# Stacked attention layers with group and layer norm over eight batches

A Trainium2 kernel in raw Bass, and a series of changes to it. Each change is traced through the code, then its result is given.

The kernel runs eight batches through attention layers 0 to 2, called `front`, and layer 3 with its closing normalisation, called `back`. After `alone(front(0), FRONT_SLOTS)`, each pass of the loop over `b` merges `front(b + 1)` with `back(b)`, and `alone(back(B - 1), BACK_SLOTS)` ends the work. Every engine is written as two generators of 67 and 83 slots, and `by_turns` steps them in the one order held in `TURNS`, so all engines meet the slots in the same sequence. The tensor engine forms projections, scores and weighted sums in PSUM, the scalar engine takes exponentials and copies, the vector and GpSimd engines do maxima, sums and residuals, and the sync queue moves data. Within the batches, engines are ordered only by semaphores, whose targets are `b * per_batch + n`.

## The inputs

The reference program's inputs, by name, type and shape:

~~~text
x: float32 [8, 256, 32, 32]
L0_conv_concepts: float32 [128, 32]
L0_conv_w_theta: float32 [32, 256]
L0_conv_w_phi: float32 [32, 256]
L0_conv_w_g: float32 [32, 256]
L0_conv_w_o: float32 [256, 32]
L0_conv_gamma_sa: float32 []
L0_conv_gamma_moca: float32 []
L1_conv_Wq: float32 [32, 256]
L1_conv_bq: float32 [32]
L1_conv_Wk: float32 [32, 256]
L1_conv_bk: float32 [32]
L1_conv_Wv: float32 [256, 256]
L1_conv_bv: float32 [256]
L1_conv_gamma: float32 [1]
L2_conv_gn_w: float32 [256]
L2_conv_gn_b: float32 [256]
L2_conv_qkv_w: float32 [768, 256]
L2_conv_qkv_b: float32 [768]
L2_conv_proj_w: float32 [256, 256]
L2_conv_proj_b: float32 [256]
L3_conv_gn_gamma: float32 [256]
L3_conv_gn_beta: float32 [256]
L3_conv_wq: float32 [256, 256]
L3_conv_bq: float32 [256]
L3_conv_wk: float32 [256, 256]
L3_conv_bk: float32 [256]
L3_conv_wv: float32 [256, 256]
L3_conv_bv: float32 [256]
L3_conv_wo: float32 [256, 256]
L3_conv_bo: float32 [256]
L3_conv_ln_gamma: float32 [256]
L3_conv_ln_beta: float32 [256]
~~~

## The kernel

This version passes the check below. Parts that the changes do not touch are left out, as marked.

~~~python
from contextlib import ExitStack
import concourse.bass as bass
from concourse import mybir
F32 = mybir.dt.float32
F32R = mybir.dt.float32r
ALU = mybir.AluOpType
ACT = mybir.ActivationFunctionType
AX = mybir.AxisListType
B = 8
C = 256
T = 1024
P = 128
CH = C // P
IC, IW = 2, 512
NT = T // P
L = 32
HEADS = C // L
QUAD = P // L
STACK = 3 * L
ROW = STACK
EPS = 1e-5
GROUP = C // 32
W_COLS = {}
# ... lines 24 to 28 left out
W_TOTAL = _at
V_COLS = {}
_at = 0
for _name, _n in (("gn_w2", 2), ("gn_b2", 2), ("bq2", 2), ("bk2", 2), ("bo2", 2), ("gn_w3", 2), ("gn_b3", 2),
                  ("bq3", 2), ("bk3", 2), ("bo3", 2), ("ln_w", 2), ("ln_b", 2), ("bq1", 1), ("bk1", 1),
                  ("gamma_sa", 1), ("gamma_moca", 1), ("gamma1", 1)):
    V_COLS[_name] = slice(_at, _at + _n)
    _at += _n
V_TOTAL = _at
MAX_SLOTS = NT // 2
STEPS = NT
CHUNK_SLOTS = STEPS // IC + 2
FRONT_SLOTS = (2 + MAX_SLOTS + 1 + STEPS + 7) + (3 + MAX_SLOTS + 1 + IC * CHUNK_SLOTS) \
    + (3 + 4 + MAX_SLOTS + 1 + IC * CHUNK_SLOTS + 1)
STEPS3 = IC * NT
HEAD_SLOTS = QUAD * MAX_SLOTS + 2 + STEPS3 + 2
BACK_SLOTS = 3 + 3 + 1 + CH * HEAD_SLOTS + 4
LEAD = 5
def turns():
    order, front = [], 0
    for back in range(BACK_SLOTS):
        order.append(False)
        while back >= LEAD and front * (BACK_SLOTS - LEAD) < (back + 1 - LEAD) * FRONT_SLOTS:
            order.append(True)
            front += 1
    assert front == FRONT_SLOTS
    return order
TURNS = turns()
def by_turns(front, back):
    for of_front in TURNS:
        next(front if of_front else back)
def alone(side, slots):
    for _ in range(slots):
        next(side)
class Signal:
    def __init__(self, sem, per_batch):
        self.sem, self.per_batch = sem, per_batch
    def at(self, b, n):
        return b * self.per_batch + n
def attention_layers(nc, x, weights, vectors, value_biases, small, concepts, constants, lat_dram, out):
    with ExitStack() as ctx:
        def sb(name, shape, dt=F32):
            return ctx.enter_context(nc.sbuf_tensor(name, shape, dt))
        def signal(name, per_batch=1):
            return Signal(ctx.enter_context(nc.semaphore(name)), per_batch)
        ps = ctx.enter_context(nc.psum_tensor("ps", [P, 8, IW], F32))
# ... lines 75 to 176 left out
        inverse = {n: signal(f"l{n}_inverse", c) for n, c in ((1, IC), (2, IC), (3, IC * CH))}
        taken = signal("l3_taken", IC * CH)
        normed = {n: signal(f"l{n}_normed", 4) for n in (1, 2, 3)}
        l1_res = signal("l1_res", 4)
        l2_proj = signal("l2_proj", 4)
        l2_res = signal("l2_res", 4)
        gn = {n: {s: signal(f"gn{n}_{s}", c) for s, c in
                  (("chan", 2), ("mean_ps", 1), ("mean", 1), ("dev", 1), ("dev_sq", 1), ("var", 1), ("var_ps", 1),
                   ("std", 1), ("inv", 1), ("scale", 1), ("ms", 1), ("bias", 1), ("h", 2))} for n in (2, 3)}
        xd_copied = signal("xd_copied", 16)
        stacked = [signal(f"stacked{u}", 16 * 6 * QUAD) for u in range(CH)]
        l3_proj = signal("l3_proj", 4)
        l3_y = signal("l3_y", 4)
        l3_sq = signal("l3_sq", 4)
        l3_var = signal("l3_var", IC)
        l3_std = signal("l3_std", IC)
        l3_rstd = signal("l3_rstd", IC)
        l3_n = signal("l3_n", 4)
        l3_g = signal("l3_g", 4)
# ... lines 196 to 198 left out
        def bf32(ap):
            return ap.bitcast(F32)
        def cols(i):
            return slice(i * IW, (i + 1) * IW)
        def tile(i):
            return slice(i * P, (i + 1) * P)
        def vcol(name, n=0):
            a = V_COLS[name].start + n
            return vec[:, a:a + 1]
        def wcol(name, kt, a, n):
            s = W_COLS[name].start + a
            return w[:, kt, s:s + n]
        block = ctx.enter_context(nc.Block())
        @block.sync
        def _(sp):
            sp.dma_start(w[:], weights.rearrange("(h p) n -> p h n", p=P)).then_inc(loaded.sem, 16)
            sp.dma_start(vec[:], vectors).then_inc(loaded.sem, 16)
            sp.dma_start(vbias[:], value_biases).then_inc(loaded.sem, 16)
            sp.dma_start(wo_con[:], small).then_inc(loaded.sem, 16)
            sp.dma_start(con1[:, 0:L], concepts).then_inc(loaded.sem, 16)
            sp.dma_start(cst[:], constants).then_inc(loaded.sem, 16)
            def latents(b, n):
                sp.wait_ge(l0_lat.sem, l0_lat.at(b, n + 1))
                sp.dma_start(lat_dram.rearrange("(i p) c -> p i c", p=P), lat).then_inc(l0_lat_out.sem, 16)
                sp.wait_ge(l0_lat_out.sem, l0_lat_out.at(b, 16 * (n + 1)))
                sp.dma_start(lat_r, lat_dram.rearrange("(l r) c -> l (r c)", l=L)).then_inc(l0_lat_in.sem, 16)
            def front(b):
                sp.dma_start(x_in[:], x_v[b]).then_inc(x_loaded.sem, 16)
                yield
                for _ in range(1 + MAX_SLOTS + 1 + STEPS):
                    yield
                latents(b, 0)
                yield
                for _ in range(4):
                    yield
                latents(b, 1)
                yield
                for _ in range(FRONT_SLOTS - (2 + MAX_SLOTS + 1 + STEPS + 6)):
                    yield
            def stacks(b, u):
                if u:
                    sp.wait_ge(scored[3].sem, scored[3].at(b, 2 * STEPS3))
                for done, src, dst, rows in ((q_hi, 0, qs, (0, 2)), (q_lo, 1, qs, (1,)),
                                             (k_hi, 2, ks, (0, 1)), (k_lo, 3, ks, (2,))):
                    if u == 0:
                        sp.wait_ge(done[3].sem, done[3].at(b, IC))
                    for r in rows:
                        for g in range(QUAD):
                            sp.dma_start(bf32(dst[L * r:L * r + L, g, :]),
                                         bf32(part[L * g:L * g + L, src, :])).then_inc(stacked[u].sem, 16)
            def back(b):
                sp.wait_ge(l2_res.sem, l2_res.at(b, 4))
                sp.dma_start(xd[:], xm[:]).then_inc(xd_copied.sem, 16)
                for _ in range(3):
                    yield
                stacks(b, 0)
                yield
                for _ in range(3 + HEAD_SLOTS - 2):
                    yield
                stacks(b, 1)
                yield
                for _ in range(1 + HEAD_SLOTS + 2):
                    yield
                for ic in range(IC):
                    for ch in range(CH):
                        sp.wait_ge(l3_out.sem, l3_out.at(b, CH * ic + ch + 1))
                        sp.dma_start(out_v[b, :, ch, cols(ic)], y[:, ch, cols(ic)]).then_inc(stored.sem, 16)
                    yield
            alone(front(0), FRONT_SLOTS)
            with sp.Fori(0, B - 1) as b:
                by_turns(front(b + 1), back(b))
            alone(back(B - 1), BACK_SLOTS)
            sp.wait_ge(stored.sem, stored.at(B, 1))
        @block.gpsimd
        def _(pool):
            pool.memset(ones[:], 1.0).then_inc(setup_pool.sem, 1)
            pool.memset(ones_over_c[:], 1.0 / C).then_inc(setup_pool.sem, 1)
            pool.memset(con1[:, L:L + 1], 1.0).then_inc(setup_pool.sem, 1)
            pool.memset(vg[:, :, L:L + 1], 1.0).then_inc(setup_pool.sem, 1)
            pool.memset(eps[:], EPS).then_inc(setup_pool.sem, 1)
            pool.memset(nmx["back"][:], 0.0).then_inc(stored.sem, 1)
            pool.memset(bf32(ones_over_p[:]), 1.0 / P).then_inc(setup_pool.sem, 1)
            def sums(b, n):
                for ic in range(IC):
                    for jg in range(4):
                        s = 4 * ic + jg
                        if jg:
                            pool.wait_ge(exped[n].sem, exped[n].at(b, s + 1))
                            if jg == 1 and ic:
                                pool.wait_ge(total[n].sem, total[n].at(b, ic))
                            if jg > 1:
                                pool.wait_ge(summed[n].sem, summed[n].at(b, 3 * ic + jg - 1))
                            pool.tensor_tensor(acc[:], pr[:, (s - 1) % 2, :, :] if jg == 1 else acc[:],
                                               pr[:, s % 2, :, :], ALU.add).then_inc(summed[n].sem, 1)
                        yield
                    pool.wait_ge(summed[n].sem, summed[n].at(b, 3 * (ic + 1)))
                    pool.tensor_tensor(acc[:, 0, :], acc[:, 0, :], acc[:, 1, :], ALU.add).then_inc(folded[n].sem, 1)
                    yield
                    yield
            def front(b):
                for _ in range(2 + MAX_SLOTS + 1 + STEPS + 7):
                    yield
                for _ in range(3 + MAX_SLOTS + 1):
                    yield
                yield from sums(b, 1)
                for _ in range(7 + MAX_SLOTS + 1):
                    yield
                yield from sums(b, 2)
                yield
            def back(b):
                for _ in range(3 + 3):
                    yield
                for u in range(CH):
                    for _ in range(QUAD * MAX_SLOTS + 2 + (u == 0)):
                        yield
                    for s in range(STEPS3):
                        ic, j = divmod(s, NT)
                        if j:
                            n = IC * u + ic
                            pool.wait_ge(exped[3].sem, exped[3].at(b, 2 * (STEPS3 * u + s) + 2))
                            if j == 1 and n:
                                pool.wait_ge(total[3].sem, total[3].at(b, n))
                            if j > 1:
                                pool.wait_ge(summed_pool.sem, summed_pool.at(b, (NT - 1) * n + j - 1))
                            pool.tensor_tensor(accb[:, 2:4, :], prb[:, (s - 1) % 2, 2:4, :] if j == 1 else
                                               accb[:, 2:4, :], prb[:, s % 2, 2:4, :], ALU.add)\
                                .then_inc(summed_pool.sem, 1)
                        yield
                    yield
                    yield
                for _ in range(4):
                    yield
            alone(front(0), FRONT_SLOTS)
            with pool.Fori(0, B - 1) as b:
                by_turns(front(b + 1), back(b))
            alone(back(B - 1), BACK_SLOTS)
        @block.tensor
        def _(pe):
            pe.wait_ge(loaded.sem, 16 * 6)
            pe.wait_ge(setup_pool.sem, 6)
            for ch in range(CH):
                mm = pe.matmul(ps[:, 0, 0:1], ones_over_c[:], vcol("bo3", ch), start=ch == 0, stop=ch == CH - 1)
            mm.then_inc(setup_pe.sem, 1)
            pe.wait_ge(setup_dve.sem, 12)
            def project(bank, name, src, m0, m, ic):
                for kt in range(CH):
                    mm = pe.matmul(ps[0:m, bank, :], wcol(name, kt, m0, m), src[:, kt, cols(ic)],
                                   start=kt == 0, stop=kt == CH - 1)
                return mm
# ... lines 348 to 354 left out
            def max_tile(b, n, count, queries, keys, it, bank):
                if count >= 2:
                    pe.wait_ge(max_sb[n].sem, max_sb[n].at(b, count - 1))
                for jc in range(IC):
                    mm = pe.matmul(ps[:, bank + jc, :], queries[0:STACK, tile(it)], keys[0:STACK, cols(jc)],
                                   start=True, stop=True)
                mm.then_inc(max_ps[n].sem, 1)
# ... lines 362 to 367 left out
            def stacked_scores(bank, queries, keys, jt, ic):
                return pe.matmul(ps[:, bank, :], keys[0:ROW + 1, tile(jt)], queries[0:ROW + 1, cols(ic)],
                                 start=True, stop=True)
# ... lines 371 to 384 left out
            def scores01(b, n, s):
                ic, jg = divmod(s, 4)
                if s == 0:
                    pe.wait_ge(shift_sb[n].sem, shift_sb[n].at(b, 1))
                else:
                    pe.wait_ge(exped[n].sem, exped[n].at(b, s))
                for j in range(2):
                    mm = stacked_scores(j, qs01, ks01, 2 * jg + j, ic)
                mm.then_inc(scored[n].sem, 1)
            def layer0(b):
                pe.wait_ge(x_loaded.sem, x_loaded.at(b, 16))
                def values0():
                    pe.wait_ge(qk_lo[0].sem, qk_lo[0].at(b, 1))
                    for jt in range(NT):
                        for kt in range(CH):
                            mm = pe.matmul(ps[:, 0, jt * L:(jt + 1) * L], x_in[:, kt, tile(jt)],
                                           wcol("g", kt, 0, L), start=kt == 0, stop=kt == CH - 1)
                    mm.then_inc(l0_g.sem, 1)
                    yield
                    pe.wait_ge(l0_v.sem, l0_v.at(b, 1))
                    pe.wait_ge(qk_lo[0].sem, qk_lo[0].at(b, 2))
                yield from stacks_and_maxima(b, 0, ("theta", "phi"), x_in, values0())
                def weigh(s):
                    ic, jg = divmod(s, 4)
                    pe.wait_ge(exped[0].sem, exped[0].at(b, s + 1))
                    for j in range(2):
                        for nt in range(4):
                            n = 4 * ic + nt
                            mm = pe.matmul(ps[:, 2, n * (L + 1):(n + 1) * (L + 1)], pr[:, s % 2, j, tile(nt)],
                                           vg[:, 2 * jg + j, :], start=s == 0 and j == 0 and nt == 0,
                                           stop=jg == 3 and j == 1, skip_group_check=True)
                    mm.then_inc(weighed[0].sem, 1)
                def times_wo(n):
                    pe.wait_ge(l0_lat_in.sem, l0_lat_in.at(b, 16 * (n + 1)))
                    for k in range(4):
                        ic, ch = divmod(k, CH)
                        pe.matmul(ps[:, k, :], wo_con[:, tile(ch)], lat_r[:, cols(ic)],
                                  start=True, stop=True).then_inc(l0_wo.sem, 1)
                for s in range(STEPS):
                    scores01(b, 0, s)
# ... lines 425 to 454 left out
                yield
            def chunks(b, n, scores):
                for ic in range(IC):
                    def weigh(jg):
# ... lines 459 to 462 left out
                        for j in range(2):
                            jt = 2 * jg + j
                            for ch in range(CH):
                                mm = pe.matmul(ps[:, 2 + ch, :], v[:, jt, tile(ch)], pr[:, s % 2, j, :],
                                               start=jt == 0, stop=jt == NT - 1)
                        mm.then_inc(weighed[n].sem, 1)
                    for jg in range(4):
                        if jg == 0 and ic:
# ... lines 471 to 477 left out
                    pe.wait_ge(folded[n].sem, folded[n].at(b, ic + 1))
                    pe.matmul(ps[:, 0, :], ones[:], acc[:, 0, :], start=True, stop=True).then_inc(total[n].sem, 1)
                    yield
            def values_slots(b, n, name, src, bank, free):
                for half in range(2):
                    free(half)
                    values(name, src, bank + 2 * half, half).then_inc(v_ps[n].sem, 1)
                    yield
                pe.wait_ge(v_sb[n].sem, v_sb[n].at(b, 2))
            def layer1(b):
                pe.wait_ge(l0_res.sem, l0_res.at(b, 8))
                yield from stacks_and_maxima(
                    b, 1, ("q1", "k1"), xm,
                    values_slots(b, 1, "v1", xm, 0, lambda half: pe.wait_ge(qk_lo[1].sem, qk_lo[1].at(b, half + 1))))
                yield from chunks(b, 1, lambda s: scores01(b, 1, s))
            def group_norm(b, n, bank):
                g = small_sb[n]
                pe.wait_ge(gn[n]["chan"].sem, gn[n]["chan"].at(b, CH))
                pe.matmul(ps[:, bank, 0:CH], group_avg, g["mv"][:, :, 0], start=True, stop=True)\
                    .then_inc(gn[n]["mean_ps"].sem, 1)
                yield
                pe.wait_ge(gn[n]["var"].sem, gn[n]["var"].at(b, 1))
                pe.matmul(ps[:, bank + 1, 0:CH], group_avg, g["var"][:], start=True, stop=True)\
                    .then_inc(gn[n]["var_ps"].sem, 1)
                yield
                yield
                pe.wait_ge(gn[n]["h"].sem, gn[n]["h"].at(b, CH))
            def layer2(b):
                yield from group_norm(b, 2, 0)
                for name, sig in (("q2", q_ps[2]), ("k2", k_ps[2])):
                    for k in range(4):
                        blk, ic = divmod(k, IC)
                        if name == "k2":
                            pe.wait_ge(q_lo[2].sem, q_lo[2].at(b, k + 1))
                        project(k, name, h, P * blk, P, ic).then_inc(sig.sem, 1)
                    yield
                yield from values_slots(b, 2, "v2", h, 0,
                                        lambda half: pe.wait_ge(k_lo[2].sem, k_lo[2].at(b, 2 * (half + 1))))
                for it in range(NT):
                    if it >= 2:
                        pe.wait_ge(max_sb[2].sem, max_sb[2].at(b, it - 1))
                    for jc in range(IC):
                        for kt in range(CH):
                            mm = pe.matmul(ps[:, 2 * (it % 2) + jc, :], qh2[:, kt, tile(it)], kh2[:, kt, cols(jc)],
                                           start=kt == 0, stop=kt == CH - 1)
                    mm.then_inc(max_ps[2].sem, 1)
                    if it % 2:
                        yield
                pe.wait_ge(max_r[2].sem, max_r[2].at(b, 1))
                shift_rows(2, "front", 0, 0)
                yield
                def scores(s):
                    ic, jg = divmod(s, 4)
                    if s == 0:
                        pe.wait_ge(shift_sb[2].sem, shift_sb[2].at(b, 1))
                    else:
                        pe.wait_ge(exped[2].sem, exped[2].at(b, s))
                    for j in range(2):
                        keys = tile(2 * jg + j)
                        pe.matmul(ps[:, j, :], ones_over_p[:], shift[:, cols(ic)], start=True, stop=False)
                        for kt in range(CH):
                            for kpart, qpart in ((kh2, qh2), (kh2, ql2), (kl2, qh2)):
                                mm = pe.matmul(ps[:, j, :], kpart[:, kt, keys], qpart[:, kt, cols(ic)],
                                               start=False, stop=kt == CH - 1 and kpart is kl2)
                    mm.then_inc(scored[2].sem, 1)
                yield from chunks(b, 2, scores)
                pe.wait_ge(normed[2].sem, normed[2].at(b, 4))
                for k in range(4):
                    ic, ch = divmod(k, CH)
                    project(k, "o2", h, P * ch, P, ic).then_inc(l2_proj.sem, 1)
                yield
            def front(b):
                yield from layer0(b)
                yield from layer1(b)
                yield from layer2(b)
            def back(b):
                yield from group_norm(b, 3, back0)
                def queries_and_keys(blk):
                    for base, name, sig in ((0, "q3", q_ps[3]), (2, "k3", k_ps[3])):
                        for ic in range(IC):
                            project(back0 + base + ic, name, hb, P * blk, P, ic).then_inc(sig.sem, 1)
                queries_and_keys(0)
                yield
                for half in range(2):
                    done = (q_lo, k_lo)[half][3]
                    pe.wait_ge(done.sem, done.at(b, IC))
                    values("v3", hb, back0 + 2 * half, half).then_inc(v_ps[3].sem, 1)
                    yield
                pe.wait_ge(v_sb[3].sem, v_sb[3].at(b, 2))
                for u in range(CH):
                    pe.wait_ge(stacked[u].sem, stacked[u].at(b, 16 * 6 * QUAD))
                    for k in range(QUAD * NT):
                        g, it = divmod(k, NT)
                        if u and k == 1:
                            pe.wait_ge(taken.sem, taken.at(b, IC * u))
                            pe.wait_ge(inverse[3].sem, inverse[3].at(b, IC * u))
                        max_tile(b, 3, QUAD * NT * u + k, qs[:, g, :], ks[:, g, :], it, back0 + 2 * (k % 2))
                        if k % 2:
                            yield
                    pe.wait_ge(max_r[3].sem, max_r[3].at(b, u + 1))
                    if u == 0:
                        queries_and_keys(1)
                        yield
                        pe.wait_ge(q_lo[3].sem, q_lo[3].at(b, 2 * IC))
                        pe.wait_ge(k_lo[3].sem, k_lo[3].at(b, 2 * IC))
                    for g in range(QUAD):
                        if g >= 2:
                            pe.wait_ge(shift_sb[3].sem, shift_sb[3].at(b, QUAD * u + g - 1))
                        shift_rows(3, "back", g, back0 + 2 * (g % 2))
                        if g % 2:
                            yield
                    pe.wait_ge(shift_sb[3].sem, shift_sb[3].at(b, QUAD * (u + 1)))
                    def scores(s, pair):
                        ic, jt = divmod(s, NT)
                        n = 2 * (STEPS3 * u + s) + pair
# ... lines 593 to 598 left out
                    def weigh(s):
# ... lines 600 to 602 left out
                        if jt == 0 and n:
                            pe.wait_ge(taken.sem, taken.at(b, n // NT))
                        for g in range(QUAD):
                            mm = pe.matmul(ps[L * g:L * g + L, back0 + 2, :],
                                           vb[:, jt, L * (QUAD * u + g):L * (QUAD * u + g + 1)],
                                           prb[:, s % 2, g, :], start=jt == 0, stop=jt == NT - 1,
                                           tile_position=(0, L * g))
                        mm.then_inc(weighed[3].sem, 1)
                    def sum_weights(ic):
                        n = IC * u + ic
                        pe.wait_ge(summed_dve.sem, summed_dve.at(b, (NT - 1) * (n + 1)))
                        pe.wait_ge(summed_pool.sem, summed_pool.at(b, (NT - 1) * (n + 1)))
                        if n:
                            pe.wait_ge(inverse[3].sem, inverse[3].at(b, n))
                        for g in range(QUAD):
                            mm = pe.matmul(ps[L * g:L * g + L, back0 + 3, :], ones[:, 0:L], accb[:, g, :],
                                           start=True, stop=True, tile_position=(0, L * g))
                        mm.then_inc(total[3].sem, 1)
                    for s in range(STEPS3):
                        scores(s, 0)
# ... lines 623 to 640 left out
                        mm = pe.matmul(ps[:, back0 + 2 * ic, :], ones_over_c[:], sq[:, ch, cols(ic)],
                                       start=ch == 0, stop=ch == CH - 1)
                    mm.then_inc(l3_var.sem, 1)
                    if ic == 0:
                        yield
                pe.wait_ge(l3_std.sem, l3_std.at(b, IC))
                yield
            alone(front(0), FRONT_SLOTS)
            with pe.Fori(0, B - 1) as b:
                by_turns(front(b + 1), back(b))
            alone(back(B - 1), BACK_SLOTS)
        @block.scalar
        def _(act):
            act.wait_ge(loaded.sem, 16 * 6)
            act.wait_ge(setup_pool.sem, 6)
            act.wait_ge(setup_dve.sem, 12)
            def idle(n):
                for _ in range(n):
                    yield
# ... lines 660 to 669 left out
            def shift_row(b, n, count, queries, bank):
                act.wait_ge(shift_ps[n].sem, shift_ps[n].at(b, count + 1))
                act.activation(queries[ROW:ROW + 1, :], ps[ROW:ROW + 1, bank:bank + 2, :], ACT.Copy)\
                    .then_inc(shift_sb[n].sem, 1)
            def exps(b, n, s):
                act.wait_ge(scored[n].sem, scored[n].at(b, s + 1))
                if s >= 2:
                    act.wait_ge(weighed[n].sem, weighed[n].at(b, s - 1))
                    if n:
                        ic, jg = divmod(s - 2, 4)
# ... lines 680 to 688 left out
            def high_parts(b, n, blk, ic, which, bank, bias, dst):
                ready, done = ((q_ps, q_hi), (k_ps, k_hi))[which]
                act.wait_ge(ready[n].sem, ready[n].at(b, IC * blk + ic + 1))
                act.activation(dst, ps[:, bank, :], ACT.Identity, bias=vcol(bias, blk)).then_inc(done[n].sem, 1)
            def front(b):
                yield from to_stacks(b, 0, (None, None))
                yield from idle(1 + MAX_SLOTS)
                shift_row(b, 0, 0, qs01, 0)
                yield
                for s in range(STEPS):
                    exps(b, 0, s)
                    yield
                yield from idle(2)
                act.wait_ge(l0_enc_ps.sem, l0_enc_ps.at(b, 1))
                act.activation(enc, ps[0:L, 0:2, :], ACT.Copy).then_inc(l0_enc.sem, 1)
                yield
                act.wait_ge(l0_d2.sem, l0_d2.at(b, 1))
                act.activation(e2, e2, ACT.Exp).then_inc(l0_e2.sem, 1)
                yield
                act.wait_ge(l0_t2.sem, l0_t2.at(b, 1))
                act.activation(p2t, ps[:, 0:2, :], ACT.Copy).then_inc(l0_p2t.sem, 1)
                yield
                yield from idle(2)
                yield from to_stacks(b, 1, ("bq1", "bk1"))
                yield from idle(2 + MAX_SLOTS)
                shift_row(b, 1, 0, qs01, 0)
                yield
                for s in range(STEPS):
                    exps(b, 1, s)
                    yield
                    if s % 4 == 3:
                        yield from idle(2)
                yield from group_std(b, 2, 0)
                for which, bias, dst in ((0, "bq2", qh2), (1, "bk2", kh2)):
                    for k in range(4):
                        blk, ic = divmod(k, IC)
                        high_parts(b, 2, blk, ic, which, k, bias, dst[:, blk, cols(ic)])
                    yield
                yield from idle(2 + MAX_SLOTS)
                act.wait_ge(shift_ps[2].sem, shift_ps[2].at(b, 1))
                act.activation(shift[:], ps[:, 0:2, :], ACT.Copy).then_inc(shift_sb[2].sem, 1)
                yield
                for s in range(STEPS):
                    exps(b, 2, s)
                    yield
                    if s % 4 == 3:
                        yield from idle(2)
                yield
            def back(b):
                yield from group_std(b, 3, back0)
                def queries_and_keys(blk):
                    for which, bias in ((0, "bq3"), (1, "bk3")):
                        for ic in range(IC):
                            high_parts(b, 3, blk, ic, which, back0 + 2 * which + ic, bias,
                                       part[:, 2 * which, cols(ic)])
                    yield
# ... lines 745 to 757 left out
                def take(u, ic):
                    n = IC * u + ic
                    act.wait_ge(weighed[3].sem, weighed[3].at(b, NT * (n + 1)))
                    act.activation(hb[:, u, cols(ic)], ps[:, back0 + 2, :], ACT.Copy).then_inc(taken.sem, 1)
# ... lines 762 to 806 left out
        def _(dve):
# ... lines 808 to 811 left out
            def scale(ap, factor):
                dve.tensor_scalar(ap, ap, factor, None, ALU.mult).then_inc(setup_dve.sem, 1)
            scale(w[:, :, W_COLS["theta"].start:W_COLS["g"].stop], C ** -0.5)
            scale(wo_con[:, 0:C], L ** -0.5)
# ... lines 816 to 821 left out
            dve.wait_ge(setup_mean.sem, 1)
            dve.tensor_scalar(wo_mean[:], wo_mean[:], 1.0 / C, None, ALU.mult).then_inc(setup_dve.sem, 1)
            dve.wait_ge(setup_dve.sem, 10)
            dve.tensor_tensor(w[:, :, W_COLS["o3"]], w[:, :, W_COLS["o3"]],
# ... lines 826 to 829 left out
            def idle(n):
                for _ in range(n):
                    yield
            def low_stacks(b, n, biases):
                for k, (dst, r, bias) in enumerate(zip((qs01, ks01), (1, 2), biases)):
                    dve.wait_ge(qk_hi[n].sem, qk_hi[n].at(b, k + 1))
                    rows = slice(L * r, L * r + L)
                    into = dst[rows, :].rearrange("p (i n) -> p i n", i=IC)
                    src = ps[rows, 2 * k:2 * k + 2, :]
                    if bias is None:
                        dve.tensor_tensor(into, src, bf32(into), ALU.subtract).then_inc(qk_lo[n].sem, 1)
                    else:
                        dve.scalar_tensor_tensor(out=into, in0=src, scalar=vcol(bias)[rows, :], in1=bf32(into),
                                                 op0=ALU.add, op1=ALU.subtract).then_inc(qk_lo[n].sem, 1)
                yield
            def low_parts(b, n, blk, ic, which, bank, bias, hi, dst):
                ready, done = ((q_hi, q_lo), (k_hi, k_lo))[which]
                dve.wait_ge(ready[n].sem, ready[n].at(b, IC * blk + ic + 1))
                dve.scalar_tensor_tensor(out=dst, in0=ps[:, bank, :], scalar=vcol(bias, blk), in1=bf32(hi),
                                         op0=ALU.add, op1=ALU.subtract).then_inc(done[n].sem, 1)
            def maximum(b, n, count, side, head, it, bank):
                dve.wait_ge(max_ps[n].sem, max_ps[n].at(b, count + 1))
                dve.tensor_reduce(nmx[side][:, head, it:it + 1], ps[:, bank:bank + 2, :], AX.XY, ALU.max,
                                  negate=True).then_inc(max_sb[n].sem, 1)
            def round_maxima(b, n, side, u=0):
                count = NT * (QUAD if side == "back" else 1)
                dve.wait_ge(max_sb[n].sem, max_sb[n].at(b, count * (u + 1)))
                dve.tensor_copy(nmx_r[side][:], nmx[side][:]).then_inc(max_r[n].sem, 1)
# ... lines 858 to 861 left out
                        round_maxima(b, n, "front")
                    if it % 2:
                        yield
            def latents(b, n):
                sums = ps[:, 2, 0:NT * (L + 1)].rearrange("p (n c) -> p n c", n=NT)
                dve.reciprocal(rlat[:], sums[:, :, L]).then_inc(l0_rlat.sem, 1)
                dve.wait_ge(l0_rlat.sem, l0_rlat.at(b, n + 1))
                dve.tensor_tensor(lat, sums[:, :, 0:L], rlat[:].unsqueeze(2).broadcast_to([P, NT, L]),
                                  ALU.mult).then_inc(l0_lat.sem, 1)
            def residual0(b, n, last=None):
                src, gamma = ((x_in, "gamma_sa"), (xm, "gamma_moca"))[n]
                if n == 0 and last is not None:
                    dve.wait_ge(xd_copied.sem, xd_copied.at(last, 16))
                for k in range(4):
                    ic, ch = divmod(k, CH)
                    dve.wait_ge(l0_wo.sem, l0_wo.at(b, 4 * n + k + 1))
                    dve.scalar_tensor_tensor(out=xm[:, ch, cols(ic)], in0=ps[:, k, :], scalar=vcol(gamma),
                                             in1=src[:, ch, cols(ic)], op0=ALU.mult, op1=ALU.add)\
                        .then_inc(l0_res.sem, 1)
                yield
            def take_values(b, n, dst, bank):
                for half in range(2):
# ... lines 884 to 890 left out
            def chunks(b, n):
                for ic in range(IC):
                    yield from idle(5)
                    dve.wait_ge(total[n].sem, total[n].at(b, ic + 1))
                    dve.reciprocal(rden[:], ps[:, 0, :]).then_inc(inverse[n].sem, 1)
                    dve.wait_ge(inverse[n].sem, inverse[n].at(b, ic + 1))
                    for ch in range(CH):
                        dve.tensor_tensor(h[:, ch, cols(ic)], ps[:, 2 + ch, :], rden[:], ALU.mult)\
# ... lines 899 to 932 left out
                dve.tensor_tensor(g["ms"][:], g["mean"][:], g["scale"][:], ALU.mult).then_inc(sig["ms"].sem, 1)
                dve.wait_ge(sig["ms"].sem, sig["ms"].at(b, 1))
                dve.tensor_tensor(g["bias"][:], vec[:, V_COLS[f"gn_b{n}"]], g["ms"][:], ALU.subtract)\
                    .then_inc(sig["bias"].sem, 1)
                dve.wait_ge(sig["bias"].sem, sig["bias"].at(b, 1))
                for ch in range(CH):
                    dve.tensor_scalar(dst[:, ch, :], src[:, ch, :], g["scale"][:, ch:ch + 1],
                                      g["bias"][:, ch:ch + 1], ALU.mult, ALU.add).then_inc(sig["h"].sem, 1)
                yield
            def front(b, last=None):
                yield from low_stacks(b, 0, (None, None))
                dve.wait_ge(l0_g.sem, l0_g.at(b, 1))
                dve.tensor_copy(vg[:, :, 0:L], ps[:, 0, 0:NT * L].rearrange("p (n c) -> p n c", n=NT))\
                    .then_inc(l0_v.sem, 1)
                yield
                yield from maxima(b, 0)
                yield from idle(1 + STEPS)
                dve.wait_ge(weighed[0].sem, weighed[0].at(b, STEPS))
                latents(b, 0)
                yield
                yield from residual0(b, 0, last)
                yield
                dve.wait_ge(l0_s2.sem, l0_s2.at(b, 1))
                s2 = ps[:, 2:4, :].rearrange("p i (n c) -> p (i n) c", n=4)
                dve.tensor_reduce(m2[:], s2, AX.X, ALU.max).then_inc(l0_m2.sem, 1)
                dve.wait_ge(l0_m2.sem, l0_m2.at(b, 1))
                dve.tensor_tensor(e2, s2, m2[:].unsqueeze(2).broadcast_to([P, NT, P]), ALU.subtract)\
                    .then_inc(l0_d2.sem, 1)
                yield
                yield
                dve.wait_ge(l0_lat_sum.sem, l0_lat_sum.at(b, 1))
                latents(b, 1)
                yield
                yield from residual0(b, 1)
                yield from low_stacks(b, 1, ("bq1", "bk1"))
                yield from take_values(b, 1, v, 0)
                yield from maxima(b, 1)
                yield
                yield from chunks(b, 1)
                yield from group_norm(b, 2, xm, h, l1_res, 0)
                for which, bias, hi, lo in ((0, "bq2", qh2, ql2), (1, "bk2", kh2, kl2)):
                    for k in range(4):
                        blk, ic = divmod(k, IC)
                        low_parts(b, 2, blk, ic, which, k, bias, hi[:, blk, cols(ic)], lo[:, blk, cols(ic)])
                    yield
                yield from take_values(b, 2, v, 0)
                yield from maxima(b, 2)
                yield
                yield from chunks(b, 2)
                for k in range(4):
                    ic, ch = divmod(k, CH)
                    dve.wait_ge(l2_proj.sem, l2_proj.at(b, k + 1))
                    dve.scalar_tensor_tensor(out=xm[:, ch, cols(ic)], in0=ps[:, k, :], scalar=vcol("bo2", ch),
                                             in1=xm[:, ch, cols(ic)], op0=ALU.add, op1=ALU.add)\
                        .then_inc(l2_res.sem, 1)
                yield
            def back(b):
                yield from group_norm(b, 3, xm, hb, l2_res, back0)
                def queries_and_keys(blk):
                    for which, bias in ((0, "bq3"), (1, "bk3")):
                        for ic in range(IC):
                            low_parts(b, 3, blk, ic, which, back0 + 2 * which + ic, bias,
                                      part[:, 2 * which, cols(ic)], part[:, 2 * which + 1, cols(ic)])
                    yield
                def add_weights(u, s):
                    ic, j = divmod(s, NT)
                    n = IC * u + ic
                    if j:
                        dve.wait_ge(exped[3].sem, exped[3].at(b, 2 * (STEPS3 * u + s) + 1))
                        if j == 1 and n:
                            dve.wait_ge(total[3].sem, total[3].at(b, n))
                        if j > 1:
                            dve.wait_ge(summed_dve.sem, summed_dve.at(b, (NT - 1) * n + j - 1))
# ... lines 1006 to 1008 left out
                def normalise(u, ic):
                    n = IC * u + ic
                    dve.wait_ge(total[3].sem, total[3].at(b, n + 1))
                    dve.reciprocal(rdenb[:], ps[:, back0 + 3, :]).then_inc(inverse[3].sem, 1)
                    dve.wait_ge(taken.sem, taken.at(b, n + 1))
                    dve.wait_ge(inverse[3].sem, inverse[3].at(b, n + 1))
                    dve.tensor_tensor(hb[:, u, cols(ic)], hb[:, u, cols(ic)], rdenb[:], ALU.mult)\
                        .then_inc(normed[3].sem, 1)
# ... lines 1017 to 1029 left out
                    for s in range(STEPS3):
                        add_weights(u, s)
                        if s == NT + 1:
                            normalise(u, 0)
                        yield
                    yield
                    normalise(u, 1)
                    yield
                yield from idle(2)
                dve.wait_ge(xd_copied.sem, xd_copied.at(b, 16))
                for ic in range(IC):
                    dve.wait_ge(l3_std.sem, l3_std.at(b, ic + 1))
                    dve.reciprocal(rstd[:, ic, :], rstd[:, ic, :]).then_inc(l3_rstd.sem, 1)
                    dve.wait_ge(l3_rstd.sem, l3_rstd.at(b, ic + 1))
                    for ch in range(CH):
                        k = CH * ic + ch
                        dve.tensor_tensor(y[:, ch, cols(ic)], y[:, ch, cols(ic)], rstd[:, ic, :], ALU.mult)\
                            .then_inc(l3_n.sem, 1)
                        dve.wait_ge(l3_n.sem, l3_n.at(b, k + 1))
                        dve.scalar_tensor_tensor(out=y[:, ch, cols(ic)], in0=y[:, ch, cols(ic)],
                                                 scalar=vcol("ln_w", ch), in1=xd[:, ch, cols(ic)],
                                                 op0=ALU.mult, op1=ALU.add).then_inc(l3_g.sem, 1)
                    yield
            alone(front(0), FRONT_SLOTS)
            with dve.Fori(0, B - 1) as b:
                by_turns(front(b + 1, b), back(b))
            alone(back(B - 1), BACK_SLOTS)
def kernel(**inputs):
    import numpy as np
    import concourse.bacc as bacc
    from concourse.bass_utils import run_bass_kernel_spmd
    a = {k: np.asarray(t) for k, t in inputs.items()}
    three = lambda t: np.concatenate([t] * 3, axis=-1)
    qkv = a["L2_conv_qkv_w"].T
    weights = np.concatenate([
# ... lines 1065 to 1090 left out
    args = [nc.dram_tensor(k, t.shape, mybir.dt.from_np(t.dtype), kind="ExternalInput").ap()
            for k, t in arrays.items()]
    lat_dram = nc.dram_tensor("latents", (T, L), F32).ap()
    out = nc.dram_tensor("out", (B, C, T), F32, kind="ExternalOutput").ap()
# ... lines 1095 to 1098 left out
~~~

## The check

Each version is built for the chip and then run in the instruction-level simulator with its race detector on. The run must end, and the outputs must be finite and agree with the reference within bounds. A version can fail by a data race (a PSUM bank conflict among them), a semaphore race, a deadlock, NaN or inf, wrong values, a read of memory that it has not written, or a refusal by the build. The simulator fills memory that was never written with NaN and refuses most reads of bytes that still belong to an earlier tile.

## Change 1, to the kernel above

~~~diff
--- before.py
+++ after.py
@@ -183,7 +183,7 @@
         gn = {n: {s: signal(f"gn{n}_{s}", c) for s, c in
                   (("chan", 2), ("mean_ps", 1), ("mean", 1), ("dev", 1), ("dev_sq", 1), ("var", 1), ("var_ps", 1),
                    ("std", 1), ("inv", 1), ("scale", 1), ("ms", 1), ("bias", 1), ("h", 2))} for n in (2, 3)}
-        xd_copied = signal("xd_copied", 16)
+        xd_copied = signal("xd_copied")
         stacked = [signal(f"stacked{u}", 16 * 6 * QUAD) for u in range(CH)]
         l3_proj = signal("l3_proj", 4)
         l3_y = signal("l3_y", 4)
@@ -247,8 +247,6 @@
                             sp.dma_start(bf32(dst[L * r:L * r + L, g, :]),
                                          bf32(part[L * g:L * g + L, src, :])).then_inc(stacked[u].sem, 16)
             def back(b):
-                sp.wait_ge(l2_res.sem, l2_res.at(b, 4))
-                sp.dma_start(xd[:], xm[:]).then_inc(xd_copied.sem, 16)
                 for _ in range(3):
                     yield
                 stacks(b, 0)
@@ -868,10 +866,8 @@
                 dve.wait_ge(l0_rlat.sem, l0_rlat.at(b, n + 1))
                 dve.tensor_tensor(lat, sums[:, :, 0:L], rlat[:].unsqueeze(2).broadcast_to([P, NT, L]),
                                   ALU.mult).then_inc(l0_lat.sem, 1)
-            def residual0(b, n, last=None):
+            def residual0(b, n):
                 src, gamma = ((x_in, "gamma_sa"), (xm, "gamma_moca"))[n]
-                if n == 0 and last is not None:
-                    dve.wait_ge(xd_copied.sem, xd_copied.at(last, 16))
                 for k in range(4):
                     ic, ch = divmod(k, CH)
                     dve.wait_ge(l0_wo.sem, l0_wo.at(b, 4 * n + k + 1))
@@ -939,7 +935,7 @@
                     dve.tensor_scalar(dst[:, ch, :], src[:, ch, :], g["scale"][:, ch:ch + 1],
                                       g["bias"][:, ch:ch + 1], ALU.mult, ALU.add).then_inc(sig["h"].sem, 1)
                 yield
-            def front(b, last=None):
+            def front(b):
                 yield from low_stacks(b, 0, (None, None))
                 dve.wait_ge(l0_g.sem, l0_g.at(b, 1))
                 dve.tensor_copy(vg[:, :, 0:L], ps[:, 0, 0:NT * L].rearrange("p (n c) -> p n c", n=NT))\
@@ -950,7 +946,7 @@
                 dve.wait_ge(weighed[0].sem, weighed[0].at(b, STEPS))
                 latents(b, 0)
                 yield
-                yield from residual0(b, 0, last)
+                yield from residual0(b, 0)
                 yield
                 dve.wait_ge(l0_s2.sem, l0_s2.at(b, 1))
                 s2 = ps[:, 2:4, :].rearrange("p i (n c) -> p (i n) c", n=4)
@@ -987,6 +983,8 @@
                         .then_inc(l2_res.sem, 1)
                 yield
             def back(b):
+                dve.wait_ge(l2_res.sem, l2_res.at(b, 4))
+                dve.tensor_copy(xd[:], xm[:]).then_inc(xd_copied.sem, 1)
                 yield from group_norm(b, 3, xm, hb, l2_res, back0)
                 def queries_and_keys(blk):
                     for which, bias in ((0, "bq3"), (1, "bk3")):
@@ -1036,7 +1034,6 @@
                     normalise(u, 1)
                     yield
                 yield from idle(2)
-                dve.wait_ge(xd_copied.sem, xd_copied.at(b, 16))
                 for ic in range(IC):
                     dve.wait_ge(l3_std.sem, l3_std.at(b, ic + 1))
                     dve.reciprocal(rstd[:, ic, :], rstd[:, ic, :]).then_inc(l3_rstd.sem, 1)
@@ -1052,7 +1049,7 @@
                     yield
             alone(front(0), FRONT_SLOTS)
             with dve.Fori(0, B - 1) as b:
-                by_turns(front(b + 1, b), back(b))
+                by_turns(front(b + 1), back(b))
             alone(back(B - 1), BACK_SLOTS)
 def kernel(**inputs):
     import numpy as np
~~~

The copy of `xm` into `xd` moves from a DMA on the sync queue to a `tensor_copy` at the head of the vector engine's `back`, and every wait on `xd_copied` goes. Two things are to be checked: whether the last `scalar_tensor_tensor` of `back` reads `xd` only after that copy has written it, and whether `residual0` rewrites `xm` only after the copy has read it.

The copy stands first in `back`, behind `dve.wait_ge(l2_res.sem, l2_res.at(b, 4))`. Right after it `group_norm` makes the vector engine wait on `ms`, raised by a vector instruction that follows the copy in a strict FIFO queue. The closing `scalar_tensor_tensor` comes later on that engine, and so does `residual0(b + 1, 0)`, which is front slot 16, taken after back slot 23. Both places hold.

The next write of `xd` decides. Front slot 66 is taken after back slot 81, since 66 * 78 = 5148 is below 77 * 67 = 5159, so `TURNS` ends with back slot 82. That slot holds `ic` = 1, whose last instruction reads `xd[:, ch, cols(ic)]` at `ch` = 1 and raises `l3_g`. The wait just before it, on `l3_n`, reaches only through the `tensor_tensor` ahead of it.

The next pass opens with the copy, which overwrites all of `xd`. Its wait on `l2_res` counts increments from front slot 66, issued before slot 82. No wait covers that last read, and queue order is not completion: write and read of `xd` race.

Verdict: it fails with a data race.

Result: the version failed with a data race.

~~~text
RaceCondition: Single-core race (core 0)
WRITE(xd) without proper synchronization with prior op READ(xd) which is DVE instruction #340, but this WRITE is only synchronized with DVE instructions through #339.
Prior Instruction I-5638 : DVE TensorScalarPtr wait:S[l3_n]>=R[DVE_tmp_4920] out=[dt.float32@prb_set+1536:[[4096, 128], [1, 512]]] in=[dt.float32@prb_set+1536:[[4096, 128], [1, 512]], dt.float32@vec_set+21:[[29, 128], [1, 1]], dt.float32@xd_set+1536:[[2048, 128], [1, 512]]] op0=AluOpType.mult reverse0=False op1=AluOpType.add reverse1=False apply_transpose=False is_tensor_scalar_addr=False is_scalar_tensor_tensor=True is_tensor_tensor_scan=False negate_second_output=False  update:S[l3_g]++1
[cut]
~~~

## Change 2, to the kernel above

~~~diff
--- before.py
+++ after.py
@@ -950,7 +950,7 @@
                 dve.wait_ge(weighed[0].sem, weighed[0].at(b, STEPS))
                 latents(b, 0)
                 yield
-                yield from residual0(b, 0, last)
+                yield from residual0(b, 0)
                 yield
                 dve.wait_ge(l0_s2.sem, l0_s2.at(b, 1))
                 s2 = ps[:, 2:4, :].rearrange("p i (n c) -> p (i n) c", n=4)
@@ -1036,7 +1036,6 @@
                     normalise(u, 1)
                     yield
                 yield from idle(2)
-                dve.wait_ge(xd_copied.sem, xd_copied.at(b, 16))
                 for ic in range(IC):
                     dve.wait_ge(l3_std.sem, l3_std.at(b, ic + 1))
                     dve.reciprocal(rstd[:, ic, :], rstd[:, ic, :]).then_inc(l3_rstd.sem, 1)
~~~

The vector engine's two waits on `xd_copied` go, one by no longer passing `last` to `residual0` and one before the closing loop of `back`, while the sync queue's DMA stays. Two things are to be checked: whether that DMA has finished reading `xm` before `residual0` rewrites it, and whether `xd` has fully landed before the last `scalar_tensor_tensor` reads it.

The sync queue issues `sp.dma_start(xd[:], xm[:])` in back slot 0 and the 24 transfers of `stacks(b, 0)` in slot 3. The copy spans 128 partitions and each stack transfer 32, so by the DMA page of the Trainium skill each uses all 16 engines. That page also says an engine's semaphore increment lands only after all its earlier writes. `stacked[0]` at 16 * 6 * QUAD = 384 per batch therefore means that the copy has read `xm` and written `xd`. The tensor engine waits for this count in back slot 6.

`residual0(b + 1, 0)` follows `dve.wait_ge(weighed[0].sem, weighed[0].at(b, STEPS))`. The matmuls that raise it need `exped[0]`, hence `scores01` from front slot 7 on, which the tensor engine takes after back slot 13. The rewrite of `xm` is behind the copy's read.

The last `scalar_tensor_tensor` follows `normalise`, which waits on `total[3]`. `sum_weights` raises that on the tensor engine, after the wait on `stacked[0]` in program order. `xd` has landed by then, in the final batch too.

Verdict: it passes the check.

Result: the version passed the check.

## Change 3, to the kernel above

~~~diff
--- before.py
+++ after.py
@@ -183,7 +183,7 @@
         gn = {n: {s: signal(f"gn{n}_{s}", c) for s, c in
                   (("chan", 2), ("mean_ps", 1), ("mean", 1), ("dev", 1), ("dev_sq", 1), ("var", 1), ("var_ps", 1),
                    ("std", 1), ("inv", 1), ("scale", 1), ("ms", 1), ("bias", 1), ("h", 2))} for n in (2, 3)}
-        xd_copied = signal("xd_copied", 16)
+        xd_copied = signal("xd_copied")
         stacked = [signal(f"stacked{u}", 16 * 6 * QUAD) for u in range(CH)]
         l3_proj = signal("l3_proj", 4)
         l3_y = signal("l3_y", 4)
@@ -238,17 +238,15 @@
             def stacks(b, u):
                 if u:
                     sp.wait_ge(scored[3].sem, scored[3].at(b, 2 * STEPS3))
+                    sp.nop()
                 for done, src, dst, rows in ((q_hi, 0, qs, (0, 2)), (q_lo, 1, qs, (1,)),
                                              (k_hi, 2, ks, (0, 1)), (k_lo, 3, ks, (2,))):
-                    if u == 0:
-                        sp.wait_ge(done[3].sem, done[3].at(b, IC))
+                    sp.wait_ge(done[3].sem, done[3].at(b, IC * (u + 1)))
                     for r in rows:
                         for g in range(QUAD):
                             sp.dma_start(bf32(dst[L * r:L * r + L, g, :]),
                                          bf32(part[L * g:L * g + L, src, :])).then_inc(stacked[u].sem, 16)
             def back(b):
-                sp.wait_ge(l2_res.sem, l2_res.at(b, 4))
-                sp.dma_start(xd[:], xm[:]).then_inc(xd_copied.sem, 16)
                 for _ in range(3):
                     yield
                 stacks(b, 0)
@@ -306,6 +304,9 @@
                 yield from sums(b, 2)
                 yield
             def back(b):
+                pool.wait_ge(stored.sem, stored.at(b, 1))
+                pool.wait_ge(l2_res.sem, l2_res.at(b, 4))
+                pool.tensor_copy(xd[:], xm[:]).then_inc(xd_copied.sem, 1)
                 for _ in range(3 + 3):
                     yield
                 for u in range(CH):
@@ -871,7 +872,7 @@
             def residual0(b, n, last=None):
                 src, gamma = ((x_in, "gamma_sa"), (xm, "gamma_moca"))[n]
                 if n == 0 and last is not None:
-                    dve.wait_ge(xd_copied.sem, xd_copied.at(last, 16))
+                    dve.wait_ge(xd_copied.sem, xd_copied.at(last, 1))
                 for k in range(4):
                     ic, ch = divmod(k, CH)
                     dve.wait_ge(l0_wo.sem, l0_wo.at(b, 4 * n + k + 1))
@@ -1036,7 +1037,7 @@
                     normalise(u, 1)
                     yield
                 yield from idle(2)
-                dve.wait_ge(xd_copied.sem, xd_copied.at(b, 16))
+                dve.wait_ge(xd_copied.sem, xd_copied.at(b, 1))
                 for ic in range(IC):
                     dve.wait_ge(l3_std.sem, l3_std.at(b, ic + 1))
                     dve.reciprocal(rstd[:, ic, :], rstd[:, ic, :]).then_inc(l3_rstd.sem, 1)
~~~

The copy of `xm` into `xd` moves from a sync DMA to a GpSimd `tensor_copy` behind waits on `stored` and `l2_res`, `xd_copied` counts by one, and `stacks` waits on each part for both `u`. Two things are to be checked: whether the copy is ordered against every other access of `xd` and `xm`, and whether the counts `IC * (u + 1)` are reached before `stacks` needs them.

The copy of batch `b` reads `xm` after `l2_res.at(b, 4)`, raised by the vector engine's final residual of `front(b)`. `stored` gets 1 from the memset of `nmx["back"]` and 4 * 16 = 64 from each batch's stores, so `stored.at(b, 1)` means the stores of batch `b - 1` are done. Those carry `y` after the closing `scalar_tensor_tensor` has written it, so the old `xd` has been read. With one increment per batch, `xd_copied.at(b, 1)` is b + 1. `residual0(b + 1, 0)` waits for it before rewriting `xm`, and the closing loop waits for it before reading `xd`. Both waits of the copy are on work of the previous pass, of `front(0)` or of setup, so they are met. The sync queue loses its wait on `l2_res`, but its load of `x_in` in front slot 0, taken after back slot 5, still stands behind the waits of `stacks(b, 0)` in slot 3 on layer 3's parts, which follow every matmul and residual of `front(b)`.

For `u` = 0 the counts of 2 are as in the kernel. For `u` = 1 they are 4, raised by `queries_and_keys(1)` around back slot 22, while `stacks(b, 1)` is slot 41 and first waits for 32 `scored[3]`. The tensor engine raises those only after its own waits on `q_lo[3]` and `k_lo[3]` at 2 * IC = 4, and each low part waits for its high part. The four counts are already reached.

Verdict: it passes the check.

Result: the version passed the check.

## Change 4, to the kernel above

~~~diff
--- before.py
+++ after.py
@@ -37,22 +37,26 @@
 V_TOTAL = _at
 MAX_SLOTS = NT // 2
 STEPS = NT
-CHUNK_SLOTS = STEPS // IC + 2
-FRONT_SLOTS = (2 + MAX_SLOTS + 1 + STEPS + 7) + (3 + MAX_SLOTS + 1 + IC * CHUNK_SLOTS) \
-    + (3 + 4 + MAX_SLOTS + 1 + IC * CHUNK_SLOTS + 1)
 STEPS3 = IC * NT
+CHUNK = lambda scores: [scores] + [scores + 16] * 3 + [16, 10]
+FRONT_COSTS = (
+    [32, 8] + [10] * MAX_SLOTS + [8] + [7] * STEPS + [6, 40, 20, 20, 16, 10, 50]
+    + [32, 16, 16] + [10] * MAX_SLOTS + [8] + IC * CHUNK(2)
+    + [20, 10, 20, 32, 32, 16, 16] + [10] * MAX_SLOTS + [8] + IC * CHUNK(14) + [32])
+BACK_COSTS = (
+    [20, 10, 20] + [32, 16, 16]
+    + [10] * (QUAD * MAX_SLOTS) + [32] + [6, 6] + [10] * STEPS3 + [5, 10]
+    + [10] * (QUAD * MAX_SLOTS) + [6, 6] + [10] * STEPS3 + [5, 10]
+    + [20, 20, 30, 30])
+FRONT_SLOTS, BACK_SLOTS = len(FRONT_COSTS), len(BACK_COSTS)
 HEAD_SLOTS = QUAD * MAX_SLOTS + 2 + STEPS3 + 2
-BACK_SLOTS = 3 + 3 + 1 + CH * HEAD_SLOTS + 4
-LEAD = 5
 def turns():
-    order, front = [], 0
-    for back in range(BACK_SLOTS):
-        order.append(False)
-        while back >= LEAD and front * (BACK_SLOTS - LEAD) < (back + 1 - LEAD) * FRONT_SLOTS:
-            order.append(True)
-            front += 1
-    assert front == FRONT_SLOTS
-    return order
+    def middles(costs, of_front):
+        done, total = 0, sum(costs)
+        for cost in costs:
+            yield (done + cost / 2) / total, of_front
+            done += cost
+    return [of_front for _, of_front in sorted([*middles(BACK_COSTS, False), *middles(FRONT_COSTS, True)])]
 TURNS = turns()
 def by_turns(front, back):
     for of_front in TURNS:
@@ -223,7 +227,6 @@
                 sp.wait_ge(l0_lat_out.sem, l0_lat_out.at(b, 16 * (n + 1)))
                 sp.dma_start(lat_r, lat_dram.rearrange("(l r) c -> l (r c)", l=L)).then_inc(l0_lat_in.sem, 16)
             def front(b):
-                sp.dma_start(x_in[:], x_v[b]).then_inc(x_loaded.sem, 16)
                 yield
                 for _ in range(1 + MAX_SLOTS + 1 + STEPS):
                     yield
@@ -296,6 +299,7 @@
                     yield
                     yield
             def front(b):
+                pool.dma_start(x_in[:], x_v[b]).then_inc(x_loaded.sem, 16)
                 for _ in range(2 + MAX_SLOTS + 1 + STEPS + 7):
                     yield
                 for _ in range(3 + MAX_SLOTS + 1):
@@ -330,6 +334,7 @@
                     yield
             alone(front(0), FRONT_SLOTS)
             with pool.Fori(0, B - 1) as b:
+                pool.wait_ge(weighed[2].sem, weighed[2].at(b, STEPS))
                 by_turns(front(b + 1), back(b))
             alone(back(B - 1), BACK_SLOTS)
         @block.tensor
@@ -391,7 +396,9 @@
                 for j in range(2):
                     mm = stacked_scores(j, qs01, ks01, 2 * jg + j, ic)
                 mm.then_inc(scored[n].sem, 1)
-            def layer0(b):
+            def layer0(b, last):
+                if last is not None:
+                    pe.wait_ge(l2_res.sem, l2_res.at(last, 4))
                 pe.wait_ge(x_loaded.sem, x_loaded.at(b, 16))
                 def values0():
                     pe.wait_ge(qk_lo[0].sem, qk_lo[0].at(b, 1))
@@ -546,8 +553,8 @@
                     ic, ch = divmod(k, CH)
                     project(k, "o2", h, P * ch, P, ic).then_inc(l2_proj.sem, 1)
                 yield
-            def front(b):
-                yield from layer0(b)
+            def front(b, last=None):
+                yield from layer0(b, last)
                 yield from layer1(b)
                 yield from layer2(b)
             def back(b):
@@ -647,7 +654,7 @@
                 yield
             alone(front(0), FRONT_SLOTS)
             with pe.Fori(0, B - 1) as b:
-                by_turns(front(b + 1), back(b))
+                by_turns(front(b + 1, b), back(b))
             alone(back(B - 1), BACK_SLOTS)
         @block.scalar
         def _(act):
~~~

`TURNS` is now sorted from slot costs, the load of `x_in` moves to the GpSimd queue behind a wait on `weighed[2]`, and `layer0` waits on `l2_res`. Two things are to be checked: whether the `weighed[2]` wait puts the load behind every earlier use of the bytes of `x_in`, and whether the new order in `TURNS` lets every engine's waits be met.

`weighed[2]` rises once per `jg` in each of two `ic`, eight times a batch, so `weighed[2].at(b, STEPS)` is the last weighing of `front(b)`. Matmuls complete in program order, as the PSUM page of the Trainium skill states, so every matmul of layer 0 on `x_in` and every later one on `v` is done. The vector engine's read in `residual0(b, 0)` is behind it as well, because `layer1` waits for `l0_res.at(b, 8)`. What remains of `front(b)` uses `ones`, `acc`, `pr`, `h`, `w`, `vec`, `rden`, `ps` and `xm`. The wait precedes `by_turns`, so the load follows all earlier uses.

The lists have 67 and 83 entries with rising middles, and all engines walk the same merge. The two new waits are on `front(b)`, all of it ahead of this pass in every engine's program order, and `l2_res.at(last, 4)` also keeps banks 0 to 3 until the last residual of `front(b)` has read them. One load raises 16 per batch, as `layer0` expects. `residual0` needs `xd_copied` in front slot 16, at 170/1068, and the sync copy is back slot 0, at 10/940. `latents(b, 0)` falls in front slot 15 on sync and vector alike.

Verdict: it passes the check.

Result: the version passed the check.

## Change 5, on top of change 4

~~~diff
--- before.py
+++ after.py
@@ -227,6 +227,7 @@
                 sp.wait_ge(l0_lat_out.sem, l0_lat_out.at(b, 16 * (n + 1)))
                 sp.dma_start(lat_r, lat_dram.rearrange("(l r) c -> l (r c)", l=L)).then_inc(l0_lat_in.sem, 16)
             def front(b):
+                sp.dma_start(x_in[:], x_v[b]).then_inc(x_loaded.sem, 16)
                 yield
                 for _ in range(1 + MAX_SLOTS + 1 + STEPS):
                     yield
@@ -299,7 +300,6 @@
                     yield
                     yield
             def front(b):
-                pool.dma_start(x_in[:], x_v[b]).then_inc(x_loaded.sem, 16)
                 for _ in range(2 + MAX_SLOTS + 1 + STEPS + 7):
                     yield
                 for _ in range(3 + MAX_SLOTS + 1):
~~~

The load of `x_in` returns from GpSimd's `front` to the sync engine's, while the wait on `weighed[2]` stays on GpSimd. Two things are to be checked: whether the waits ahead of the load on the sync queue put it behind every earlier use of the bytes of `x_in`, and whether the load's place in `TURNS` lets the wait on `x_loaded` in `layer0` be met.

The middle of back slot 0 is 10/940 = 0.011, of front slot 0 16/1068 = 0.015, and of back slot 1 25/940 = 0.027. On the sync queue the load thus follows back slot 0, which holds `sp.wait_ge(l2_res.sem, l2_res.at(b, 4))`. The vector engine raises the fourth `l2_res` after `l2_proj.at(b, 4)`, and the tensor engine raises that with the last "o2" projection of `front(b)`. Matmuls complete in program order, so all reads of `x_in` in layer 0 and of `v` in layers 1 and 2 are over. The vector read in `residual0(b, 0)` is earlier in its FIFO queue. The load is ordered without GpSimd's wait.

`front(0)` loads with no wait before it. In each pass the sync queue needs only `l2_res.at(b, 4)` ahead of the load, counted from `front(b)`, which asks nothing of `layer0(b + 1)`. The tensor engine takes front slot 0 after the same back slot 0 and waits for that same `l2_res` count. One load per batch raises `x_loaded` by 16, which meets `x_loaded.at(b, 16)`. GpSimd's `weighed[2]` count is raised within `front(b)` too.

Verdict: it passes the check.

Result: the version passed the check.
